# A change to a kernel

A Trainium2 kernel in Tile. Each change is traced through the code before it is run; then its result is given, and at the end why.

## The inputs

From the reference program:

~~~python
kernel_name = 'mk_prb_d1_jaxref_r4_b4dbb0'
~~~

The reference program's inputs, by name, type and shape:

~~~text
L0_attn_x: float32 [2, 1024, 512]
L0_attn_Wq: float32 [512, 512]
L0_attn_bq: float32 [512]
L0_attn_Wk: float32 [128, 512]
L0_attn_bk: float32 [128]
L0_attn_Wv: float32 [128, 512]
L0_attn_bv: float32 [128]
L0_attn_Wo: float32 [512, 512]
L0_attn_bo: float32 [512]
L0_attn_qn_w: float32 [32]
L0_attn_kn_w: float32 [32]
L0_attn_scale: float32 []
L0_ffn_W_gate: float32 [16, 512]
L0_ffn_W_qkv: float32 [1536, 512]
~~~

## The kernel

This version passes the check below. Parts that the changes do not touch are left out, as marked.

~~~python
import math
from contextlib import ExitStack
import concourse.bass as bass
import concourse.tile as tile
from concourse import mybir
from concourse._compat import with_exitstack
from concourse.masks import make_identity
F32 = mybir.dt.float32
F32R = mybir.dt.float32r
I32 = mybir.dt.int32
AF = mybir.ActivationFunctionType
ALU = mybir.AluOpType
AX = mybir.AxisListType
PSUM = bass.MemoryType.PSUM
DRAM = bass.MemoryType.DRAM
B, S, D = 2, 1024, 512
H, KV, HD = 16, 4, 32
NA = 784
WIN = 64
NBLK = B * S // 128
NSEL = 4
LN_EPS = 1e-5
RMS_EPS = 1e-8
MASK_FILL = -10000.0
# ... lines 25 to 37 stand in the diff
    def constants(self):
        nc, tc, a = self.nc, self.tc, self.a
        k = self.k = self.ctx.enter_context(tc.tile_pool(name="keep", bufs=1))
        self.dr = self.ctx.enter_context(tc.tile_pool(name="dram", bufs=1, space=DRAM))
        self.ident = k.tile([128, 128], F32, name="ident")
# ... lines 43 to 48 left out
        with tc.tile_pool(name="tmp", bufs=1) as tmp:
# ... lines 50 to 62 left out
        self.kf = k.tile([96, B * S], F32R, name="kf")
# ... lines 64 to 77 stand in the diff
        self.qf = [self.dr.tile([H * HD, B * S], F32, name=f"qf_{s}") for s in "hl"]
    def split(self, h, l, x, eng):
        self.nc.scalar.copy(h, x)
        eng.tensor_tensor(l, x, h.bitcast(F32), ALU.subtract)
    def newton_rsqrt(self, pool, out, v, shape, name):
# ... lines 83 to 86 left out
        nc.scalar.activation(y, t, AF.Exp, scale=-0.5)
# ... lines 88 to 149 stand in the diff
        s = 1
        while s < n:
            y = self.p.tile(list(x.shape), F32, tag="cs", bufs=3, name=f"{name}{s}")
            nc.vector.tensor_copy(y[:, :s], x[:, :s])
            nc.vector.tensor_tensor(y[:, s:], x[:, s:], x[:, : n - s], ALU.add)
            x, s = y, 2 * s
        return x
# ... lines 157 to 167 stand in the diff
        total = run[:, NBLK - 1, :]
        a = p.tile([128, NBLK, H], F32, bufs=1, name="rk_a")
        nc.vector.tensor_tensor(a, run, count, ALU.subtract)
        nc.vector.tensor_tensor(a, a, before, ALU.add)
        nt = p.tile([128, H, 1], F32, bufs=1, name="rk_nt")
# ... lines 173 to 181 left out
        ends = ends[:, :, 0].unsqueeze(1).broadcast_to([128, NBLK, H])
        heads = p.tile([128, 2, NBLK], F32, bufs=1, name="rk_h")
        for i, x in enumerate((self.first, self.slot)):
            nc.vector.tensor_tensor(a, ends, x.unsqueeze(2).broadcast_to([128, NBLK, H]), ALU.is_le)
# ... lines 186 to 192 stand in the diff
            self.jsel.unsqueeze(1).broadcast_to([128, NBLK, NSEL]), ALU.is_equal,
        )
        nc.vector.tensor_reduce(self.bnd[:, 5:6], own, AX.X, ALU.max)
        nc.vector.tensor_scalar(self.bnd[:, 5:6], self.bnd[:, 5:6], 1.0 / (NSEL - 0.5), None, ALU.mult)
    def scatter(self):
        nc, tc = self.nc, self.tc
        self.sc = []
        for t in range(NBLK):
            i = nc.gpsimd.indirect_dma_start(
                out=self.xs[:, :],
                out_offset=bass.IndirectOffsetOnAxis(ap=self.pos[:, t : t + 1], axis=0),
                in_=self.xg[t // 4][t % 4],
                in_offset=None,
            )
            for q in self.sc:
# ... lines 208 to 230 stand in the diff
            nc.vector.tensor_reduce(
                st[:, j % 4].rearrange("p i d -> p (i d)"), tmp.rearrange("p n d -> p d n"), AX.X, ALU.add
            )
            if j % 4 < 3:
                continue
            j0 = j - 3
            nc.scalar.dma_start(
# ... lines 238 to 249 stand in the diff
            tc.add_manual_dep(
                ld.ins, q.ins.name,
# ... lines 252 to 274 stand in the diff
                out=self.kvf[:, t].rearrange("p i d -> p (i d)"),
                out_offset=None,
                in_=self.kvs[:, :],
                in_offset=bass.IndirectOffsetOnAxis(ap=self.pos[:, t : t + 1], axis=0),
            )
    def k_stack(self, g, ks, psum, tag):
# ... lines 281 to 290 left out
        ps = psum.tile([128, 512], F32, tag=tag, name=f"kst{g}")
        for t in range(4):
            nc.tensor.transpose(
# ... lines 294 to 306 stand in the diff
        return h, l
    def small_tables(self, w):
        nc, a = self.nc, self.a
        self.ones = w.tile([128, 128], F32, name="ones")
# ... lines 311 to 319 left out
        self.upper = w.tile([128, 128], F32, name="upper")
# ... lines 321 to 325 left out
        for h in range(H):
# ... lines 327 to 347 stand in the diff
        nc.gpsimd.tensor_scalar(wv[:, 1, 0, :], qk[:, 32:64], qk[:, 64:65], None, ALU.mult)
# ... lines 349 to 360 left out
        pr = w.tile([128, 2, HD], F32, name="prw")
        nc.vector.tensor_tensor(pr, wv[:, :, 0, :], wv[:, :, 0, :], ALU.mult)
        nc.vector.tensor_tensor(pr, pr[:, :, :], pr[:, :, :], ALU.max)
        pm = w.tile([128, 2, HD // 2], F32, name="pmw")
# ... lines 365 to 383 stand in the diff
        for ts in batches:
            self.ln_blocks(self.p, [self.xg[g][t] for t in ts])
    def ln_blocks(self, p, xs):
        nc, n = self.nc, len(xs)
        st = p.tile([128, 4, 6], F32, name="bst")
# ... lines 389 to 398 left out
        for i, x in enumerate(xs):
            nc.scalar.activation(x, x, AF.Identity, bias=sh[:, i : i + 1], scale=rs[:, i : i + 1])
    def transposes_x(self, g):
        nc = self.nc
# ... lines 403 to 409 stand in the diff
                )
            sl = slice(t * 128, (t + 1) * 128)
            self.split(xh[:, :, sl], xl[:, :, sl], ps, nc.vector)
        self.xt[g] = (xh, xl)
    def product(self, out, terms):
        n = len(terms)
        for i, (lhs, rhs) in enumerate(terms):
            self.nc.tensor.matmul(out, lhsT=lhs, rhs=rhs, start=i == 0, stop=i == n - 1)
    def token_terms(self, g, t, wts, lo, n):
        xh, xl = self.xt[g]
        wh, wl = wts
        sl = slice(t * 128, (t + 1) * 128)
        r = []
        for kc in range(4):
            r += [
                (xh[:, kc, sl], wh[:, kc, lo : lo + n]),
                (xh[:, kc, sl], wl[:, kc, lo : lo + n]),
                (xl[:, kc, sl], wh[:, kc, lo : lo + n]),
            ]
        return r
    def qkv(self, g, t):
        nc, p = self.nc, self.p
# ... lines 432 to 448 stand in the diff
    def shift_v(self, g):
        nc = self.nc
        b0 = 4 * g + (0 if g % 2 else 1)
        b1 = 4 * g + 4
        nc.scalar.dma_start(self.vs[0:64, b0:b1], self.va[64:128, b0 - 1 : b1 - 1])
        nc.scalar.dma_start(self.vs[64:128, b0:b1], self.va[0:64, b0:b1])
# ... lines 455 to 457 left out
        qk = self.qk[g, t]
        eng = nc.vector if g == 3 else nc.gpsimd
        ta = p.tile([128, 20, HD], F32, tag="ta", bufs=1, name=f"ta{g}_{t}")
        tb = p.tile([128, 20, HD], F32, tag="tb", bufs=1, name=f"tb{g}_{t}")
        for i, lo, n in ((0, 0, H), (1, H, KV)):
# ... lines 463 to 472 left out
    def rms(self, g):
        nc, p = self.nc, self.p
        v = p.tile([128, 4, 20], F32, name="rmv")
        rr = self.rr[g] = p.tile([128, 4, 20], F32, tag="rr", name=f"rr{g}")
        nc.vector.tensor_scalar(v, self.ss, 1.0 / HD, RMS_EPS, ALU.mult, ALU.add)
        self.newton_rsqrt(p, rr, v, [128, 4, 20], "rm")
    def norm_qk(self, g, t):
        qk = self.qk[g, t]
# ... lines 481 to 483 left out
    def gate(self, g):
# ... lines 485 to 490 left out
        e = p.tile(sh, F32, name="ge")
# ... lines 492 to 500 left out
        nc.vector.tensor_reduce(m, e, AX.X, ALU.max)
        nc.vector.tensor_tensor(q, e, bc(m), ALU.is_ge)
# ... lines 503 to 515 stand in the diff
                    (wh[:, kc, sl], xh[:, kc, :]),
# ... lines 517 to 545 stand in the diff
        acc = p.tile([128, 4, H], F32, name="qb")
        for kc in range(4):
            t = p.tile([128, H, HD], F32, tag="sq", bufs=1, name=f"qbt{kc}")
            f = t.rearrange("p h d -> p (h d)")
# ... lines 550 to 556 stand in the diff
        nc.vector.tensor_scalar(
            self.bnd[:, 1:2], self.bnd[:, 1:2], D / (HD * SCORE_LIMIT**2), None, ALU.mult
        )
    def v_bound(self):
        nc, b = self.nc, self.bnd
        t = self.p.tile([128, 4], F32, name="vb")
        for i, v in enumerate((self.wa[0][:, :, 640:768].bitcast(F32), self.ba[:, 640:768])):
            ax = AX.X if i else AX.XY
            nc.vector.tensor_reduce(t[:, 0:1], v, ax, ALU.max)
            nc.vector.tensor_reduce(t[:, 1:2], v, ax, ALU.min)
            nc.vector.tensor_scalar(t[:, 1:2], t[:, 1:2], -1.0, None, ALU.mult)
            nc.vector.tensor_tensor(t[:, 2 + i : 3 + i], t[:, 0:1], t[:, 1:2], ALU.max)
        nc.vector.scalar_tensor_tensor(t[:, 2:3], t[:, 2:3], float(D), t[:, 3:4], ALU.mult, ALU.add)
        nc.vector.tensor_scalar(b[:, 3:4], t[:, 2:3], 1.0 / VALUE_LIMIT, None, ALU.mult)
    def decide(self):
        nc, p = self.nc, self.p
        b = self.bnd
        nc.vector.tensor_reduce(b[:, 2:3], self.kmax, AX.X, ALU.max)
        nc.vector.tensor_tensor(b[:, 1:2], b[:, 1:2], b[:, 2:3], ALU.mult)
# ... lines 576 to 628 stand in the diff
                main[i - LAG][3]()
# ... lines 630 to 642 left out
        for _, fn in fill:
# ... lines 644 to 651 left out
    def load_stack(self, dst, src, rows, cols, order):
        for i, s in enumerate(order):
            self.nc.sync.dma_start(
                dst[i * 32 : (i + 1) * 32].bitcast(F32),
                src[s][rows, cols].rearrange("(h d) t -> d h t", d=HD),
# ... lines 657 to 663 stand in the diff
            if i < len(units):
                items.append((430, units[i][0]))
            if i >= 2:
# ... lines 667 to 681 stand in the diff
                q0 = (4 * u + n) * 64
                k0 = max(0, q0 - (0 if half else 64))
# ... lines 684 to 718 left out
        def back():
            pa = box["pa"]
            if u == 0:
                self.numa = self.fnu.tile([128, 512], F32, tag="nu", name=f"na{s}_{c}")
# ... lines 723 to 737 left out
            for t in range(4):
                nc.tensor.matmul(
# ... lines 740 to 743 left out
                    rhs=pa[:, :, t, :],
                    start=c == 0 and u == 0,
                    stop=c == KV - 1 and u == 1,
# ... lines 747 to 753 stand in the diff
                self.nta.append(nt)
# ... lines 755 to 794 stand in the diff
                box["l"] = f.tile([128, 4, 512], F32R, tag="atl", bufs=1, name=f"atl{s}")
            bc = self.fsc.tile([128, 512], F32, tag="sc", name=f"bc{s}_{c}")
# ... lines 797 to 800 left out
        def oproj(t, part):
# ... lines 802 to 810 left out
                    )
# ... lines 812 to 818 stand in the diff
            nc.vector.tensor_tensor(r, r, po, ALU.add)
            self.res[s * 4 + t] = r
# ... lines 821 to 823 left out
    def ffn_units(self, s):
        b, qc = divmod(s, 2)
        return [
            self.ffn_unit(s, b, qc, c, kb, kb == 0, kb == 4 * qc + 3)
            for c in range(4)
# ... lines 829 to 835 stand in the diff
        n = 512 - q0
# ... lines 837 to 841 left out
        def begin():
            if fresh and blk // 4 not in self.stacked:
                self.stacked.add(blk // 4)
                y = f.tile([128, D], F32, tag="y", bufs=2, name=f"ks{blk}")
# ... lines 846 to 852 stand in the diff
            box["p"], box["q"] = pf, self.qsf
        def score(i):
            pf, qs = box["p"], box["q"]
            if pf[i] is None:
                pf[i] = f.tile([128, 2, 512], F32, tag="pf", bufs=PF, name=f"pf{s}_{c}_{kb}_{i}")
            if True:
                for j in range(2):
                    sc = self.fsc.tile([128, 512], F32, tag="sc", name=f"sf{s}_{c}_{kb}_{i}_{j}")
# ... lines 861 to 874 left out
        def back():
            pf = box["p"]
            if first:
                self.numf = self.fnu.tile([128, 512], F32, tag="nu", name=f"nf{s}_{c}")
# ... lines 879 to 884 left out
            for t in range(4):
                nc.tensor.matmul(
                    self.numf[32 * t : 32 * t + 32, q0:512],
                    lhsT=self.kvf[:, blk, 1, :],
                    rhs=pf[t // 2][:, t % 2, q0:512],
                    start=first,
                    stop=last,
                    skip_group_check=True,
                )
            if last:
                nt = f.tile([128, 512], F32, tag="ntf", bufs=5, name=f"ntf{s}_{c}")
                nc.scalar.copy(nt, self.numf)
                if c == 0:
                    self.ntf = []
                self.ntf.append((nt, self.acc))
                if c == 3:
# ... lines 901 to 907 stand in the diff
            for c in range(4):
# ... lines 909 to 917 left out
            ds = f.tile([128, 512], F32, tag="pf", bufs=PF, name=f"dnf{s}")
# ... lines 919 to 921 left out
            dt = self.fsc.tile([128, 4, 128], F32, tag="sc", name=f"dt{s}")
            for t in range(4):
                nc.tensor.transpose(dt[:, t, :], box["ds"][:, t * 128 : (t + 1) * 128], self.ident)
# ... lines 925 to 931 left out
            yp = self.fsc.tile([128, 512], F32, tag="sc", name=f"yp{s}_{t}")
# ... lines 933 to 956 left out
    def general(self):
        nc, tc, a = self.nc, self.tc, self.a
        N = B * S
        with ExitStack() as c:
            dr = c.enter_context(tc.tile_pool(name="gdram", bufs=1, space=DRAM))
            wp = c.enter_context(tc.tile_pool(name="gw", bufs=1))
            g = g_pool = self.g = c.enter_context(tc.tile_pool(name="g", bufs=2))
            self.gps = c.enter_context(tc.tile_pool(name="gps", bufs=2, space=PSUM))
            self.gpo = c.enter_context(tc.tile_pool(name="gpo", bufs=2, space=PSUM))
            self.dense_kv()
# ... lines 967 to 973 stand in the diff
            nc.sync.dma_start(kv_d.rearrange("(n p) i d -> p n i d", p=128), self.kvf)
# ... lines 975 to 1034 left out
    def dense_kv(self):
        nc, tc, g, a = self.nc, self.tc, self.g, self.a
        with tc.tile_pool(name="gkv", bufs=1) as wp:
            w = wp.tile([128, 4, 1024], F32, name="gkvw")
            nc.sync.dma_start(w, a["wkv"].rearrange("(c p) n -> p c n", p=128))
            for t in range(NBLK):
# ... lines 1041 to 1048 left out
                kv = self.gps.tile([128, 2, 512], F32, tag="gsc", bufs=1, name=f"gkv{t}")
                for i in range(2):
                    for kc in range(4):
                        nc.tensor.matmul(
# ... lines 1053 to 1066 stand in the diff
        sc = self.gps.tile([128, 2, 512], F32, tag="gsc", bufs=1, name=f"gsc{kind}_{qb}_{t}")
# ... lines 1068 to 1075 left out
        e = g.tile([128, S], F32, tag="ge", name=f"ge{kind}_{qb}_{t}")
# ... lines 1077 to 1104 left out
        nc.vector.tensor_scalar(o[:, t * HD : (t + 1) * HD], pv[:, :HD], m, None, ALU.mult)
@with_exitstack
# ... lines 1107 to 1124 stand in the diff
    cs = np.stack([np.repeat(cos, 2, 1), np.stack([-sin, sin], -1).reshape(S, HD)], 0).astype(f)
    cs = cs.reshape(2, 8, 128, HD).transpose(2, 0, 1, 3)
    d = {
# ... lines 1128 to 1135 stand in the diff
        "qks": np.concatenate([i["L0_attn_qn_w"], i["L0_attn_kn_w"], i["L0_attn_scale"].reshape(1)]),
        "cs": cs,
# ... lines 1138 to 1154 left out
~~~

## The check

Each version is built for the chip and then run in the instruction-level simulator with its race detector on. The run must end, and the outputs must be finite and agree with the reference within bounds. A version can fail by a data race, a semaphore race, a deadlock, NaN or inf, wrong values, a read of memory that it has not written, or a refusal by the build. The simulator fills memory that was never written with NaN and refuses most reads of bytes that still belong to an earlier tile. Tile gives a tile its slot at its first write; tiles of one tag take their slots in the order in which the code first writes them, while other ready work may be reordered; a deadlock over slots is found when the kernel is built.

## Change 1, to the kernel above

~~~diff
--- before.py
+++ after.py
@@ -25,13 +25,21 @@
 INV_SQRT_HD = 1.0 / math.sqrt(HD)
 SCORE_LIMIT = 60.0
 VALUE_LIMIT = 1e6
-ORDER = [1, 3, 0, 2]
+ORDER = [1, 0, 3, 2]
 LAG = 2
-TAIL = 4
-HEAD = 12
+TAIL = 6
+EARLY = 2400
+LEAD = 16000
+PER_TILE = 1500
+GAP = 9000
+BY_VECTOR = (1, 0)
 FILL_BY = 0.95
 PF = 5
 T2 = 16
+ACC = 4
+RES = 6
+DECIDE = 24
+QKB = 5
 class Fused:
     def __init__(self, ctx, tc, a):
         self.ctx, self.tc, self.nc, self.a = ctx, tc, tc.nc, a
@@ -64,14 +72,14 @@
         self.kvf = k.tile([128, NBLK, 2, HD], F32, name="kvf")
         self.va = k.tile([128, NBLK, KV * HD], F32, name="va")
         self.vs = k.tile([128, NBLK, KV * HD], F32, name="vs")
-        self.qs0 = k.tile([96, 4, 512], F32R, name="qs0")
-        self.ka0 = k.tile([96, 1, 576], F32R, name="ka0")
-        self.nstack = 1
         self.bo = k.tile([128, D], F32, name="bo")
         self.oh = k.tile([128, NBLK, H], F32, name="oh")
         self.top = k.tile([128, NBLK], F32, name="top")
         self.pos = k.tile([128, NBLK], I32, name="pos")
         self.flag = k.tile([1, 1], I32, name="flag")
+        self.bnd = k.tile([128, 8], F32, name="bnd")
+        self.kmax = k.tile([128, NBLK], F32, name="kmax")
+        self.vmax = k.tile([128, NBLK], F32, name="vmax")
         self.xs = self.dr.tile([B * S, D], F32, name="xs")
         self.kvs = self.dr.tile([B * S, 2 * HD], F32, name="kvs")
         self.qa = [self.dr.tile([(H + KV) * HD, B * S], F32, name=f"qa_{s}") for s in "hl"]
@@ -88,62 +96,107 @@
         nc.vector.scalar_tensor_tensor(t, v, -0.5, y, ALU.mult, ALU.mult)
         nc.vector.tensor_tensor(t, t, y, ALU.mult)
         nc.vector.scalar_tensor_tensor(out, t, 1.5, y, ALU.add, ALU.mult)
-    def projections(self):
-        nc, tc, a = self.nc, self.tc, self.a
+    def pool(self, stack, name, side, space=None, bufs=1):
+        kw = {"space": space} if space else {}
+        return stack.enter_context(
+            self.tc.tile_pool(name=name, side=side, reuse_waits="tile", bufs=bufs, **kw)
+        )
+    def run(self):
+        nc, tc = self.nc, self.tc
         nc.scalar.preload_act_table_set("natural_log_exp_and_others")
         with ExitStack() as c:
-            w = c.enter_context(tc.tile_pool(name="wts", bufs=1))
-            self.p = c.enter_context(tc.tile_pool(name="work", bufs=2))
-            self.ps = c.enter_context(tc.tile_pool(name="ps", bufs=3, space=PSUM))
-            self.pt = c.enter_context(tc.tile_pool(name="pt", bufs=2, space=PSUM))
-            self.xg, self.xt, self.qk, self.rr = {}, {}, {}, {}
-            self.load_x(0)
-            self.wa = self.weights(w, self.p, "wa", NA, nc.vector)
-            self.small_tables(w)
-            self.ln(0, [[0], [1], [2], [3]])
-            self.transposes_x(0)
-            self.load_x(1)
-            self.wq = self.weights(w, self.p, "wq", D, nc.gpsimd)
-            for g in range(4):
-                if g < 2:
-                    self.load_x(g + 2)
-                for t in range(4):
-                    self.qkv(g, t)
-                    if t > 0 and g < 3:
-                        self.rope(g, t - 1)
-                    if t == 1 and g > 0:
-                        self.queries_out(g - 1)
-                self.gate(g)
-                if g < 3:
-                    self.rope(g, 3)
-                    self.ln(g + 1)
-                else:
-                    self.rank()
-                    self.scatter()
-                self.shift_v(g)
-                self.rms(g)
-                if g < 2:
-                    self.ffn_q(g, 0)
-                    self.transposes_x(g + 1)
-                    self.ffn_q(g, 2)
-                elif g == 2:
-                    self.transposes_x(3)
-            self.ffn_q(2, 0)
-            self.ffn_q(2, 2)
-            self.ffn_q(3, 0)
+            self.fsc = self.pool(c, "fsc", None, PSUM, 5)
+            self.fnu = self.pool(c, "fnu", None, PSUM, 2)
+            self.fmi = self.pool(c, "fmi", None, PSUM, 1)
+            tok, work, wa = ExitStack(), ExitStack(), ExitStack()
+            self.tk = self.pool(tok, "tok", "right")
+            self.p = self.pool(work, "work", "right", bufs=2)
+            self.w = self.pool(work, "wts", "right")
+            self.projections(self.pool(wa, "wa", "right"))
+            wa.close()
+            with tc.manual_schedule(engines={mybir.EngineType.PE}):
+                self.mix(c, tok, work)
+    def projections(self, wa):
+        w = self.w
+        self.xg, self.xt, self.qk, self.rr = {}, {}, {}, {}
+        self.load_x(0)
+        self.wa = self.weights(wa, self.tk, "wa", NA, self.nc.vector, "t2", T2)
+        self.small_tables(w)
+        self.ln(0, [[0], [1], [2], [3]])
+        self.transposes_x(0)
+        self.load_x(1)
+        self.wq = self.weights(w, self.tk, "wq", D, self.nc.gpsimd, "t2", T2)
+        for g in range(4):
+            if g < 2:
+                self.load_x(g + 2)
             for t in range(4):
-                self.rope(3, t)
-            self.q_bound()
-            self.v_bound()
-            self.attn_stacks(ORDER[0], 0, 0, early=True)
-            self.selected_kv()
-            self.decide()
-            self.queries_out(3)
-            self.ffn_q(3, 2)
+                self.qkv(g, t)
+                if t > 0 and g < 3:
+                    self.rope(g, t - 1)
+                if t == 1 and g > 0:
+                    self.queries_out(g - 1)
+            self.shift_v(g)
+            if g == 3:
+                self.v_bound()
+                break
+            self.gate(g)
+            self.rope(g, 3)
+            self.ln(g + 1)
+            self.rms(g)
+            self.ffn_q(g, (0, 1))
+            self.transposes_x(g + 1)
+            self.ffn_q(g, (2, 3))
+    def mix(self, c, tok, work):
+        nc, tc = self.nc, self.tc
+        self.res, self.ys, self.stacked, self.open = {}, {}, set(), False
+        self.fill = []
+        for n, s in enumerate(ORDER):
+            at = self.attn_items(s)
+            mi = self.proj_items(ORDER[n - 1]) if n else []
+            k = 4
+            self.fill += at[:k]
+            while k < len(at) or mi:
+                self.fill += mi[:1] + at[k : k + 1]
+                mi, k = mi[1:], k + 1
+        self.fill += [(6000, lambda: None)] + self.proj_items(ORDER[-1])
+        self.l1 = self.pool(c, "l1", "left", bufs=2)
+        self.ffn_q(3, (0,))
+        self.gate(3)
+        self.rank()
+        self.scatter()
+        wkv = self.a["wkv"].rearrange("(c p) n -> p c n", p=128)
+        self.wkv = []
+        for i in range(2):
+            self.wkv.append(self.l1.tile([128, 2, 1024], F32, tag="w8", name=f"wkv{i}"))
+            nc.scalar.dma_start(self.wkv[i], wkv[:, 2 * i : 2 * i + 2])
+        self.rms(3)
+        for t in range(4):
+            self.rope(3, t)
+        self.ffn_q(3, (1, 2))
+        self.consume(EARLY)
+        self.ffn_q(3, (3,))
+        self.queries_out(3)
+        self.q_bound()
+        work.close()
+        self.l2 = self.pool(c, "l2", "left")
+        self.wo_h, self.wo_l = self.weights(self.l2, self.l2, "wo", D, nc.vector, "stage", 2)
+        self.consume(LEAD)
+        self.selected_kv()
+        for g in range(4):
+            self.gather(g)
+        tok.close()
+        self.l3 = self.pool(c, "l3", "left")
+        self.consume(GAP)
+        self.interleave()
+    def consume(self, ns):
+        while ns > 0 and self.fill:
+            cost, fn = self.fill.pop(0)
+            fn()
+            ns -= cost
     def queries_out(self, g):
         for t in range(4):
             self.norm_qk(g, t)
-        for hc in (0, 2, 4):
+        for hc in range(5):
             self.transposes_qk(g, hc)
     def cumsum(self, x, n, name):
         nc = self.nc
@@ -157,11 +210,11 @@
     def rank(self):
         nc, p = self.nc, self.p
         ohf = self.oh.rearrange("p t h -> p (t h)")
-        ps = self.ps.tile([128, 1024], F32, tag="pj", name="rk")
-        nc.tensor.matmul(ps[:, 0:256], lhsT=self.upper, rhs=ohf, start=True, stop=True)
-        nc.tensor.matmul(ps[:, 512:768], lhsT=self.ones, rhs=ohf, start=True, stop=True)
-        before = ps[:, 0:256].rearrange("p (t h) -> p t h", h=H)
-        count = ps[:, 512:768].rearrange("p (t h) -> p t h", h=H)
+        ps = self.fsc.tile([128, 2, 256], F32, tag="sc", name="rk")
+        nc.tensor.matmul(ps[:, 0], lhsT=self.upper, rhs=ohf, start=True, stop=True)
+        nc.tensor.matmul(ps[:, 1], lhsT=self.ones, rhs=ohf, start=True, stop=True)
+        before = ps[:, 0].rearrange("p (t h) -> p t h", h=H)
+        count = ps[:, 1].rearrange("p (t h) -> p t h", h=H)
         c0 = p.tile([128, NBLK, H], F32, tag="cs", bufs=3, name="rk_n")
         nc.vector.tensor_copy(c0, count)
         run = self.cumsum(c0, NBLK, "rk_c")
@@ -186,7 +239,7 @@
             nc.vector.tensor_reduce(heads[:, i], a, AX.X, ALU.add)
         lo, own = heads[:, 0], heads[:, 1]
         nc.vector.tensor_scalar(lo, lo, float(H - NSEL), None, ALU.min)
-        nc.vector.tensor_scalar(self.hid, lo, 128.0, self.part, ALU.mult, ALU.add)
+        nc.vector.tensor_copy(self.hid, lo)
         nc.vector.tensor_tensor(own, own, lo, ALU.subtract)
         nc.vector.tensor_tensor(
             self.sel4, own.unsqueeze(2).broadcast_to([128, NBLK, NSEL]),
@@ -208,23 +261,30 @@
                 tc.declare_no_dep(i.ins, q.ins, reason="distinct rows")
             self.sc.append(i)
     def selected_kv(self):
-        nc, p = self.nc, self.p
+        nc, p = self.nc, self.tk
         tiles = []
         for j in range(NBLK + 2):
             if j < NBLK:
                 tiles.append(self.sorted_tile(j))
+            self.consume(PER_TILE)
             if j < 2:
                 continue
             j -= 2
-            xt, wt = tiles[j]
+            xt = tiles[j]
             if j % 4 == 0:
-                st = p.tile([128, 4, 2, HD], F32, tag="st", name=f"skvs{j}")
-            kv = self.pt.tile([128, NSEL, 2 * HD], F32, tag="tr", name=f"skv{j}")
+                st = p.tile([128, 4, 2, HD], F32, tag="st", bufs=2, name=f"skvs{j}")
+            first = nc.values_load(
+                self.hid[0:1, j : j + 1], engines=[mybir.EngineType.PE], min_val=0, max_val=H - NSEL,
+                skip_runtime_bounds_check_because="clamped to this range by rank()",
+            )
+            kv = self.fsc.tile([128, NSEL, 2 * HD], F32, tag="sc", name=f"skv{j}")
             for kc in range(4):
                 nc.tensor.matmul(
-                    kv, lhsT=xt[:, kc, :], rhs=wt[:, :, kc, :], start=kc == 0, stop=kc == 3
-                )
-            tmp = p.tile([128, NSEL, 2 * HD], F32, tag="stq", name=f"skt{j}")
+                    kv.rearrange("p n d -> p (n d)"), lhsT=xt[:, kc, :],
+                    rhs=self.wkv[kc // 2][:, kc % 2, bass.ds(first * (2 * HD), NSEL * 2 * HD)],
+                    start=kc == 0, stop=kc == 3,
+                )
+            tmp = p.tile([128, NSEL, 2 * HD], F32, tag="stq", bufs=2, name=f"skt{j}")
             nc.vector.tensor_tensor(
                 tmp, kv, self.sel4[:, j].unsqueeze(2).broadcast_to([128, NSEL, 2 * HD]), ALU.mult
             )
@@ -238,12 +298,12 @@
                 self.kvs[j0 * 128 : (j0 + 4) * 128, :].rearrange("(n p) d -> p n d", p=128),
                 st.rearrange("p n i d -> p n (i d)"),
             )
-            sq = p.tile([128, 4, 2, HD], F32, tag="stq", name=f"skq{j}")
+            sq = p.tile([128, 4, 2, HD], F32, tag="stq", bufs=2, name=f"skq{j}")
             nc.vector.tensor_tensor(sq, st, st, ALU.mult)
             nc.vector.tensor_reduce(self.kmax[:, j0 : j0 + 4], sq[:, :, 0, :], AX.X, ALU.add)
             nc.vector.tensor_reduce(self.vmax[:, j0 : j0 + 4], sq[:, :, 1, :], AX.X, ALU.max)
     def sorted_tile(self, j):
-        nc, tc, p = self.nc, self.tc, self.p
+        nc, tc, p = self.nc, self.tc, self.tk
         xs = p.tile([128, D], F32, tag="t2", bufs=T2, name=f"xs{j}")
         ld = nc.sync.dma_start(xs, self.xs[j * 128 : (j + 1) * 128, :])
         for q in self.sc:
@@ -252,23 +312,12 @@
                 mybir.DependencyInfo(mybir.DependencyClass.Sync, mybir.DependencyReason.DATA),
                 reason="slots filled",
             )
-        if j % 2 == 0:
-            self.wt = p.tile(
-                [128, 2, NSEL, 4, 2 * HD], F32, tag="xh" if j % 4 else "xl", name=f"wt{j}"
-            )
-        wt = self.wt[:, j % 2]
-        nc.gpsimd.indirect_dma_start(
-            out=wt.rearrange("p n c d -> p (n c d)"),
-            out_offset=None,
-            in_=self.a["wkv4"],
-            in_offset=bass.IndirectOffsetOnAxis(ap=self.hid[:, j : j + 1], axis=0),
-        )
-        ps = self.ps.tile([128, 4, 128], F32, tag="pj", name=f"xst{j}")
+        ps = self.fsc.tile([128, 4, 128], F32, tag="sc", name=f"xst{j}")
         for kc in range(4):
             nc.tensor.transpose(ps[:, kc, :], xs[:, kc * 128 : (kc + 1) * 128], self.ident)
         xt = p.tile([128, 4, 128], F32, tag="t2", bufs=T2, name=f"xsT{j}")
         nc.scalar.copy(xt, ps)
-        return xt, wt
+        return xt
     def gather(self, g):
         for t in range(4 * g, 4 * g + 4):
             self.nc.gpsimd.indirect_dma_start(
@@ -294,13 +343,13 @@
                 ps[:96, t * 128 : (t + 1) * 128], ks[:, t].rearrange("p i d -> p (i d)"), self.ident
             )
         nc.vector.tensor_copy(self.kf[:, g * 512 : (g + 1) * 512], ps[:96, :])
-    def weights(self, pool, stage, name, n, eng, tag="t2"):
+    def weights(self, pool, stage, name, n, eng, tag, bufs):
         h = pool.tile([128, 4, n], F32R, bufs=1, name=f"{name}_h")
         l = pool.tile([128, 4, n], F32R, bufs=1, name=f"{name}_l")
         for kc in range(4):
             for lo in range(0, n, 512):
                 sl = slice(lo, min(n, lo + 512))
-                raw = stage.tile([128, 512], F32, tag=tag, bufs=T2 if tag == "t2" else PF, name=f"{name}_r{kc}_{lo}")
+                raw = stage.tile([128, 512], F32, tag=tag, bufs=bufs, name=f"{name}_r{kc}_{lo}")
                 raw = raw[:, : sl.stop - lo]
                 self.nc.sync.dma_start(raw, self.a[name][kc * 128 : (kc + 1) * 128, sl])
                 self.split(h[:, kc, sl], l[:, kc, sl], raw, eng)
@@ -327,21 +376,20 @@
             nc.gpsimd.memset(self.hrev[:, h : h + 1], float(H - h))
         self.slot = w.tile([128, NBLK], F32, name="slot")
         self.first = w.tile([128, NBLK], F32, name="first")
-        self.part = w.tile([128, 1], F32, name="part")
-        for t, pat, ch in ((self.slot, [[128, NBLK]], 1), (self.first, [[128, NBLK]], 0), (self.part, [[0, 1]], 1)):
+        for t, pat, ch in ((self.slot, [[128, NBLK]], 1), (self.first, [[128, NBLK]], 0)):
             nc.gpsimd.iota(
                 t, pattern=pat, base=0, channel_multiplier=ch, allow_small_or_imprecise_dtypes=True
             )
         self.jsel = w.tile([128, NSEL], F32, name="jsel")
         for j in range(NSEL):
             nc.gpsimd.memset(self.jsel[:, j : j + 1], float(j))
-        self.sel4 = w.tile([128, NBLK, NSEL], F32, name="sel4")
+        self.sel4 = self.tk.tile([128, NBLK, NSEL], F32, name="sel4")
         self.ba = w.tile([128, 768], F32, name="ba")
         nc.scalar.dma_start(self.ba, a["ba"].partition_broadcast(128))
         nc.scalar.dma_start(self.bo, a["bo"].partition_broadcast(128))
         qk = w.tile([128, 65], F32, name="qkw")
         nc.scalar.dma_start(qk, a["qks"].partition_broadcast(128))
-        cs = w.tile([128, 2, 8, HD], F32, name="cs")
+        cs = self.p.tile([128, 2, 8, HD], F32, tag="ta", bufs=1, name="cs")
         nc.scalar.dma_start(cs, a["cs"])
         wv = w.tile([128, 2, 2, HD], F32, name="wv")
         nc.gpsimd.tensor_copy(wv[:, 0, 0, :], qk[:, 0:32])
@@ -365,19 +413,16 @@
         nc.vector.tensor_tensor(pm, pr[:, :, 0::2], pr[:, :, 1::2], ALU.max)
         pp = w.tile([128, HD // 2], F32, name="ppw")
         nc.vector.tensor_tensor(pp, pm[:, 0, :], pm[:, 1, :], ALU.mult)
-        self.bnd = w.tile([128, 8], F32, name="bnd")
         nc.vector.tensor_reduce(self.bnd[:, 0:1], pp, AX.X, ALU.max)
         nc.vector.tensor_scalar(
             self.bnd[:, 0:1], self.bnd[:, 0:1], (32.0 / SCORE_LIMIT) ** 2, None, ALU.mult
         )
-        self.kmax = w.tile([128, NBLK], F32, name="kmax")
-        self.vmax = w.tile([128, NBLK], F32, name="vmax")
-        self.hid = w.tile([128, NBLK], I32, name="hid")
+        self.hid = self.tk.tile([128, NBLK], I32, name="hid")
     def load_x(self, g):
         nc, a = self.nc, self.a
         self.xg[g] = []
         for t in range(4 * g, 4 * g + 4):
-            xg = self.p.tile([128, D], F32, tag="t2", bufs=T2, name=f"xg{t}")
+            xg = self.tk.tile([128, D], F32, tag="t2", bufs=T2, name=f"xg{t}")
             nc.sync.dma_start(xg, a["x"][t * 128 : (t + 1) * 128, :])
             self.xg[g].append(xg)
     def ln(self, g, batches=((0, 1, 2, 3),)):
@@ -403,7 +448,7 @@
         xh = self.p.tile([128, 4, 512], F32R, tag="xh", name=f"xh{g}")
         xl = self.p.tile([128, 4, 512], F32R, tag="xl", name=f"xl{g}")
         for t in range(4):
-            ps = self.pt.tile([128, 4, 128], F32, tag="tr", name=f"xt{g}_{t}")
+            ps = self.fnu.tile([128, 4, 128], F32, tag="nu", name=f"xt{g}_{t}")
             for kc in range(4):
                 nc.tensor.transpose(
                     ps[:, kc, :], self.xg[g][t][:, kc * 128 : (kc + 1) * 128], self.ident
@@ -432,17 +477,17 @@
         if t == 0:
             self.ss = p.tile([128, 4, 20], F32, tag="ss", name=f"ss{g}")
             self.gl = p.tile([128, 4, H], F32, tag="gl", name=f"gl{g}")
-        ps = self.ps.tile([128, 1024], F32, tag="pj", name=f"qkv{g}_{t}")
-        self.product(ps[:, 0:512], self.token_terms(g, t, self.wa, 0, 512))
-        self.product(ps[:, 512:NA], self.token_terms(g, t, self.wa, 512, NA - 512))
-        nc.vector.tensor_copy(self.gl[:, t, :], ps[:, 768:NA])
-        qk = p.tile([128, 20, HD], F32, tag="qk", bufs=6, name=f"qk{g}_{t}")
+        pr = self.fsc.tile([128, NA - 512], F32, tag="sc", name=f"kvg{g}_{t}")
+        self.product(pr, self.token_terms(g, t, self.wa, 512, NA - 512))
+        pq = self.fsc.tile([128, 512], F32, tag="sc", name=f"qp{g}_{t}")
+        self.product(pq, self.token_terms(g, t, self.wa, 0, 512))
+        qk = p.tile([128, 20, HD], F32, tag="qk", bufs=QKB, name=f"qk{g}_{t}")
+        qf = qk.rearrange("p h d -> p (h d)")
         self.qk[g, t] = qk
-        nc.vector.tensor_tensor(
-            qk, ps[:, 0:640].rearrange("p (h d) -> p h d", d=HD),
-            self.ba[:, 0:640].rearrange("p (h d) -> p h d", d=HD), ALU.add,
-        )
-        nc.vector.tensor_tensor(self.va[:, 4 * g + t, :], ps[:, 640:768], self.ba[:, 640:768], ALU.add)
+        nc.vector.tensor_copy(self.gl[:, t, :], pr[:, 256:272])
+        nc.vector.tensor_tensor(qf[:, 512:640], pr[:, 0:128], self.ba[:, 512:640], ALU.add)
+        nc.vector.tensor_tensor(self.va[:, 4 * g + t, :], pr[:, 128:256], self.ba[:, 640:768], ALU.add)
+        nc.vector.tensor_tensor(qf[:, 0:512], pq, self.ba[:, 0:512], ALU.add)
         sq = p.tile([128, 20, HD], F32, tag="sq", bufs=1, name=f"sq{g}_{t}")
         nc.scalar.activation(sq, qk, AF.Square)
         nc.vector.tensor_reduce(self.ss[:, t, :], sq, AX.X, ALU.add)
@@ -503,13 +548,12 @@
         nc.vector.tensor_tensor(q, q, self.hrev.unsqueeze(1).broadcast_to(sh), ALU.mult)
         nc.vector.tensor_reduce(s, q, AX.X, ALU.max)
         nc.vector.tensor_tensor(self.oh[:, ts, :], q, bc(s), ALU.is_equal)
-    def ffn_q(self, g, hc):
-        nc, p = self.nc, self.p
+    def ffn_q(self, g, chunks):
         xh, xl = self.xt[g]
         wh, wl = self.wq
-        ps = self.ps.tile([128, 2, 512], F32, tag="pj", name=f"fq{g}_{hc}")
-        for i in range(2):
-            sl = slice((hc + i) * 128, (hc + i + 1) * 128)
+        for c in chunks:
+            ps = self.fsc.tile([128, 512], F32, tag="sc", name=f"fq{g}_{c}")
+            sl = slice(c * 128, (c + 1) * 128)
             terms = []
             for kc in range(4):
                 terms += [
@@ -517,29 +561,25 @@
                     (wl[:, kc, sl], xh[:, kc, :]),
                     (wh[:, kc, sl], xl[:, kc, :]),
                 ]
-            self.product(ps[:, i, :], terms)
-        self.stage_out(ps, self.qf, hc, 2, g)
-    def stage_out(self, ps, dst, hc, n, g):
-        nc = self.nc
-        for i in range(n):
-            h = self.p.tile([128, 512], F32R, tag="soh", name=f"soh{g}_{hc}_{i}")
-            l = self.p.tile([128, 512], F32R, tag="sol", name=f"sol{g}_{hc}_{i}")
-            self.split(h, l, ps[:, i, :], nc.vector)
-            r, t = slice((hc + i) * 128, (hc + i + 1) * 128), slice(g * 512, (g + 1) * 512)
-            nc.sync.dma_start(dst[0][r, t], h.bitcast(F32))
-            nc.sync.dma_start(dst[1][r, t], l.bitcast(F32))
-    def transposes_qk(self, g, hc):
-        nc = self.nc
-        n = 2 if hc < 4 else 1
-        ps = self.ps.tile([128, 2, 512], F32, tag="pj", name=f"tqk{g}_{hc}")
-        for i in range(n):
-            for t in range(4):
-                nc.tensor.transpose(
-                    ps[:, i, t * 128 : (t + 1) * 128],
-                    self.qk[g, t].rearrange("p h d -> p (h d)")[:, (hc + i) * 128 : (hc + i + 1) * 128],
-                    self.ident,
-                )
-        self.stage_out(ps[:, :n, :], self.qa, hc, n, g)
+            self.product(ps, terms)
+            self.stage_out(ps, self.qf, c, g)
+    def stage_out(self, ps, dst, c, g):
+        nc, n = self.nc, dst[0].name
+        h = self.p.tile([128, 512], F32R, tag="soh", name=f"{n}h{g}_{c}")
+        l = self.p.tile([128, 512], F32R, tag="sol", name=f"{n}l{g}_{c}")
+        self.split(h, l, ps, nc.vector)
+        r, t = slice(c * 128, (c + 1) * 128), slice(g * 512, (g + 1) * 512)
+        nc.sync.dma_start(dst[0][r, t], h.bitcast(F32))
+        nc.sync.dma_start(dst[1][r, t], l.bitcast(F32))
+    def transposes_qk(self, g, c):
+        ps = self.fsc.tile([128, 512], F32, tag="sc", name=f"tqk{g}_{c}")
+        for t in range(4):
+            self.nc.tensor.transpose(
+                ps[:, t * 128 : (t + 1) * 128],
+                self.qk[g, t].rearrange("p h d -> p (h d)")[:, c * 128 : (c + 1) * 128],
+                self.ident,
+            )
+        self.stage_out(ps, self.qa, c, g)
     def q_bound(self):
         nc, p = self.nc, self.p
         wh, wl = self.wq
@@ -550,7 +590,7 @@
             nc.gpsimd.tensor_tensor(f, wh[:, kc, :].bitcast(F32), wl[:, kc, :].bitcast(F32), ALU.add)
             nc.scalar.activation(t, t, AF.Square)
             nc.vector.tensor_reduce(acc[:, kc, :], t, AX.X, ALU.add)
-        ps = self.pt.tile([128, 512], F32, tag="tr", name="qbp")
+        ps = self.fsc.tile([128, 512], F32, tag="sc", name="qbp")
         for kc in range(4):
             nc.tensor.matmul(ps[:, :H], lhsT=self.ones, rhs=acc[:, kc, :], start=kc == 0, stop=kc == 3)
         nc.vector.tensor_reduce(self.bnd[:, 1:2], ps[:, :H], AX.X, ALU.max)
@@ -576,53 +616,25 @@
         nc.vector.tensor_copy(b[:, 2:3], b[:, 1:2])
         nc.vector.tensor_reduce(b[:, 4:5], self.vmax, AX.X, ALU.max)
         nc.vector.tensor_scalar(b[:, 4:5], b[:, 4:5], 1.0 / VALUE_LIMIT**2, None, ALU.mult)
-        r = p.tile([128, 1], F32, name="bmax")
+        r = self.k.tile([128, 1], F32, name="bmax")
         nc.vector.tensor_reduce(r, b[:, 0:6], AX.X, ALU.max)
-        ps = self.pt.tile([128, 512], F32, tag="tr", name="bmp")
+        ps = self.fsc.tile([128, 512], F32, tag="sc", name="bmp")
         nc.tensor.transpose(ps[:1, :128], r, self.ident)
-        m = p.tile([1, 1], F32, name="bmm")
+        m = self.k.tile([1, 1], F32, name="bmm")
         nc.vector.tensor_reduce(m, ps[:1, :128], AX.X, ALU.max)
         nc.vector.tensor_scalar(self.flag, m, 0.98, None, ALU.is_le)
-    def fast(self):
-        nc, tc, a = self.nc, self.tc, self.a
-        with ExitStack() as c:
-            self.f = c.enter_context(tc.tile_pool(name="f", reuse_waits="tile", bufs=2))
-            self.fsc = c.enter_context(tc.tile_pool(name="fsc", reuse_waits="tile", bufs=5, space=PSUM))
-            self.fnu = c.enter_context(tc.tile_pool(name="fnu", reuse_waits="tile", bufs=2, space=PSUM))
-            self.fmi = c.enter_context(tc.tile_pool(name="fmi", reuse_waits="tile", bufs=1, space=PSUM))
-            self.res, self.ys, self.stacked = {}, {}, set()
-            for g in (0, 1, 2, 3):
-                self.gather(g)
-            with tc.manual_schedule(engines={mybir.EngineType.PE}):
-                self.interleave()
     def interleave(self):
         main = [u for s in ORDER for u in self.ffn_units(s)]
-        fill = []
-        for n, s in enumerate(ORDER):
-            at = self.attn_items(s)
-            mi = self.proj_items(ORDER[n - 1]) if n else []
-            k = 4
-            fill += at[:k]
-            while k < len(at) or mi:
-                fill += mi[:1] + at[k : k + 1]
-                mi, k = mi[1:], k + 1
-        fill += [(6000, lambda: None)] + self.proj_items(ORDER[-1])
-        fill, tail = fill[:-TAIL], fill[-TAIL:]
+        fill, tail = self.fill[:-TAIL], self.fill[-TAIL:]
         total = sum(c for c, _ in fill) / FILL_BY
         work = sum(u[0] for u in main)
         due = {}
         self.due = lambda n, fn: due.setdefault(self.now + n, []).append(fn)
         done = spent = 0.0
-        self.now = 0
-        for _ in range(HEAD):
-            cost, fn = fill.pop(0)
-            fn()
-            total -= cost / FILL_BY
-        self.open = False
         for i in range(len(main) + LAG):
             self.now = i
-            if i == 8:
-                self.wo_h, self.wo_l = self.weights(self.f, self.f, "wo", D, self.nc.vector, "pf")
+            if i == DECIDE:
+                self.decide()
             if i < len(main):
                 main[i][1]()
             if i >= LAG:
@@ -657,7 +669,7 @@
             )
     def attn_items(self, s):
         units = [
-            self.attn_unit(s, *divmod(s, 2), c, u, s == ORDER[0]) for c in range(KV) for u in range(2)
+            self.attn_unit(s, *divmod(s, 2), c, u, s in BY_VECTOR) for c in range(KV) for u in range(2)
         ]
         items = []
         for i in range(len(units) + 2):
@@ -667,15 +679,13 @@
                 items.append((1160, units[i - 2][1]))
         return items
     def attn_unit(self, s, b, half, c, u, by_vector=False):
-        nc, f = self.nc, self.f
+        nc = self.nc
         box = {}
         head = half == 0 and u == 0
         def front():
-            if s == ORDER[0] and c == 0:
-                qs, ka = self.qs0[:, :, u * 256 : u * 256 + 256], self.ka0
-            else:
-                qs, ka = self.attn_stacks(s, c, u)
-            pa = f.tile([128, 4, 4, 64], F32, tag="pa", bufs=3, name=f"pa{s}_{c}_{u}")
+            f = self.l1
+            qs, ka = self.attn_stacks(s, c, u)
+            pa = f.tile([128, 4, 4, 64], F32, tag="pa", bufs=2, name=f"pa{s}_{c}_{u}")
             for n in range(4):
                 if n % 2 == 0:
                     sc = self.fsc.tile([128, 2, 256], F32, tag="sc", name=f"sa{s}_{c}_{u}_{n}")
@@ -747,7 +757,7 @@
                     skip_group_check=True,
                 )
             if u == 1:
-                nt = f.tile([128, 512], F32, tag="nta", bufs=4, name=f"nta{s}_{c}")
+                nt = self.l2.tile([128, 512], F32, tag="nta", bufs=4, name=f"nta{s}_{c}")
                 nc.scalar.copy(nt, self.numa)
                 if c == 0:
                     self.nta = []
@@ -755,40 +765,36 @@
                 if c == KV - 1:
                     self.attn_end(s, self.dena, self.nta)
         return front, back
-    def attn_stacks(self, s, c, u, early=False):
+    def attn_stacks(self, s, c, u):
         if u == 0:
             k0, k1 = s * 512 - (64 if s % 2 else 0), s * 512 + 512
-            self.ka = self.ka0 if early else self.f.tile([96, 1, 576], F32R, tag="ka", name=f"ka{s}_{c}")
+            self.ka = self.l1.tile([96, 1, 576], F32R, tag="ka", name=f"ka{s}_{c}")
             self.load_stack(
                 self.ka[:, :, : k1 - k0], self.qa, slice((H + c) * HD, (H + c + 1) * HD), slice(k0, k1), (0, 1, 0)
             )
-        n = 512 if early else 256
         q0 = s * 512 + u * 256
-        qs = self.qs0 if early else self.f.tile([96, 4, 256], F32R, tag="qsa", bufs=3, name=f"qsa{s}_{c}_{u}")
-        self.load_stack(qs, self.qa, slice(c * 128, (c + 1) * 128), slice(q0, q0 + n), (0, 0, 1))
+        qs = self.l1.tile([96, 4, 256], F32R, tag="qsa", name=f"qsa{s}_{c}_{u}")
+        self.load_stack(qs, self.qa, slice(c * 128, (c + 1) * 128), slice(q0, q0 + 256), (0, 0, 1))
         return qs, self.ka
     def ffn_stack(self, s, c):
-        self.nstack += 1
-        if self.nstack % 2:
-            qs = self.qs0
-        else:
-            qs = self.f.tile([96, 4, 512], F32R, tag="qsf", bufs=1, name=f"qsf{s}_{c}")
+        qs = self.l1.tile([96, 4, 512], F32R, tag="w8", name=f"qsf{s}_{c}")
         self.load_stack(
             qs, self.qf, slice(c * 128, (c + 1) * 128), slice(s * 512, (s + 1) * 512), (0, 0, 1)
         )
         return qs
     def attn_end(self, s, den, nta):
-        nc, f = self.nc, self.f
-        rec = f.tile([128, 512], F32, tag="pf", bufs=PF, name=f"rec{s}")
-        r = f.tile([128, 2, 512], F32R, tag="pf", bufs=PF, name=f"rhl{s}")
+        nc, f = self.nc, self.l2
+        rec = f.tile([128, 512], F32, tag="rec", name=f"rec{s}")
+        r = f.tile([128, 2, 512], F32R, tag="rhl", name=f"rhl{s}")
         rh, rl = r[:, 0], r[:, 1]
         nc.vector.reciprocal(rec, den)
         self.split(rh, rl, rec, nc.vector)
         self.norm = nta, rh, rl
     def proj_items(self, s):
-        nc, f = self.nc, self.f
+        nc = self.nc
         box = {}
         def scale(c):
+            f = self.l2
             nta, rh, rl = self.norm
             if c == 0:
                 box["h"] = f.tile([128, 4, 512], F32R, tag="ath", bufs=1, name=f"ath{s}")
@@ -812,7 +818,7 @@
             self.open = part == 0
             if part == 0:
                 return
-            r = f.tile([128, D], F32, tag="res", bufs=5, name=f"res{s}_{t}")
+            r = self.l2.tile([128, D], F32, tag="res", bufs=RES, name=f"res{s}_{t}")
             row = (s * 4 + t) * 128
             nc.sync.dma_start(r, self.a["x"][row : row + 128, :])
             nc.gpsimd.tensor_tensor(r, r, self.bo, ALU.add)
@@ -829,7 +835,7 @@
             for kb in range(4 * qc + 4)
         ]
     def ffn_unit(self, s, b, qc, c, kb, first, last):
-        nc, f = self.nc, self.f
+        nc, f = self.nc, self.l3
         blk = b * 8 + kb
         q0 = max(0, kb - 4 * qc) * 128
         fresh = c == 0 and kb % 4 == 0
@@ -846,7 +852,7 @@
                 self.k_stack(blk // 4, y, self.fsc, "sc")
             if first:
                 self.qsf = self.ffn_stack(s, c)
-                pf = f.tile([128, 4, 512], F32, tag="acc", bufs=5, name=f"acc{s}_{c}")
+                pf = f.tile([128, 4, 512], F32, tag="acc", bufs=ACC, name=f"acc{s}_{c}")
                 pf = [pf[:, 0:2], pf[:, 2:4]]
             else:
                 pf = [None, None]
@@ -901,7 +907,7 @@
                     self.ffn_end(s, self.ntf)
         return 4 * 2 * 1.75 * n / 4 + 100, lambda: front(0), lambda: front(1), back
     def ffn_end(self, s, ntf):
-        nc, f = self.nc, self.f
+        nc, f = self.nc, self.l3
         box = {}
         def den():
             dn = self.fsc.tile([128, 512], F32, tag="sc", name=f"df{s}")
@@ -967,7 +973,7 @@
             for n in range(4):
                 ks = g_pool.tile([128, D], F32, tag="gx", name=f"ks{n}")
                 self.k_stack(n, ks, self.gps, "gt")
-            wo_h, wo_l = self.weights(wp, g, "wo", D, nc.vector, "gwst")
+            wo_h, wo_l = self.weights(wp, g, "wo", D, nc.vector, "gwst", 2)
             v_d = dr.tile([N, KV * HD], F32, name="v_d")
             nc.sync.dma_start(v_d.rearrange("(n p) d -> p n d", p=128), self.va)
             kv_d = dr.tile([N, 2, HD], F32, name="kv_d")
@@ -1053,14 +1059,15 @@
                             kv[:, i, :], lhsT=xt[:, kc, :], rhs=w[:, kc, i * 512 : (i + 1) * 512],
                             start=kc == 0, stop=kc == 3,
                         )
-                tmp = g.tile([128, 2, H, HD], F32, tag="ge", name=f"gkm{t}")
+                tmp = g.tile([128, 2, 8, 2 * HD], F32, tag="ge", name=f"gkm{t}")
                 for i in range(2):
                     nc.vector.tensor_tensor(
-                        tmp[:, i], kv[:, i, :].rearrange("p (h d) -> p h d", d=HD),
-                        self.oh[:, t].unsqueeze(2).broadcast_to([128, H, HD]), ALU.mult,
+                        tmp[:, i], kv[:, i, :].rearrange("p (h d) -> p h d", d=2 * HD),
+                        self.oh[:, t, i * 8 : i * 8 + 8].unsqueeze(2).broadcast_to([128, 8, 2 * HD]), ALU.mult,
                     )
                 nc.vector.tensor_reduce(
-                    self.kvf[:, t], tmp.rearrange("p i h d -> p i d h"), AX.X, ALU.add
+                    self.kvf[:, t].rearrange("p i d -> p (i d)"),
+                    tmp.rearrange("p i h d -> p d (i h)"), AX.X, ALU.add,
                 )
     def general_head(self, kind, qb, t, qs, ks, vs, o):
         nc, g = self.nc, self.g
@@ -1107,18 +1114,14 @@
 def fused_kernel(ctx: ExitStack, tc: tile.TileContext, **a):
     m = Fused(ctx, tc, a)
     m.constants()
-    m.projections()
+    m.run()
     fits = tc.nc.values_load(m.flag[0:1, 0:1], min_val=0, max_val=1)
-    with tc.If(fits == 1) as cmp:
-        m.fast()
-    with cmp.Else():
+    with tc.If(fits == 0):
         m.general()
 def host_layout(i):
     import numpy as np
     f = np.float32
     wqkv = i["L0_ffn_W_qkv"]
-    wkv = wqkv[D:].reshape(2, H, HD, 4, 128).transpose(1, 4, 3, 0, 2).reshape(H, 128, 8 * HD)
-    wkv4 = np.stack([wkv[n : n + H - NSEL + 1] for n in range(NSEL)], 2)
     inv = (f(1.0) / np.power(f(10000.0), np.arange(0, HD, 2, dtype=f) / f(HD))).astype(f)
     fr = np.arange(S, dtype=f)[:, None] * inv[None, :]
     cos, sin = np.cos(fr), np.sin(fr)
@@ -1128,8 +1131,7 @@
         "x": i["L0_attn_x"].reshape(B * S, D),
         "wa": np.concatenate([i["L0_attn_Wq"], i["L0_attn_Wk"], i["L0_attn_Wv"], i["L0_ffn_W_gate"]], 0).T,
         "wq": wqkv[:D].T,
-        "wkv4": wkv4.reshape((H - NSEL + 1) * 128, NSEL * 8 * HD),
-        "wkv": wqkv[D:].T,
+        "wkv": wqkv[D:].reshape(2, H, HD, D).transpose(3, 1, 0, 2).reshape(D, 2 * H * HD),
         "wo": i["L0_attn_Wo"].T,
         "ba": np.concatenate([i["L0_attn_bq"], i["L0_attn_bk"], i["L0_attn_bv"]]),
         "bo": i["L0_attn_bo"],
~~~

### Trace

1. The diff, hunk by hunk.
- Constants: ORDER becomes [1,0,3,2]; new EARLY, LEAD, PER_TILE, GAP, ACC=4, RES=6, QKB=5.
- `constants`: qs0/ka0 go; bnd, kmax, vmax move to the keep pool.
- `run`/`projections`/`mix`/`consume`: one PSUM layout (fsc 5, fnu 2, fmi 1); right pools tok, work, wts, wa; left pools l1, l2, l3; `mix` runs under `manual_schedule` for PE.
- `rank`: one bank `[128, 2, 256]`; hid holds the plain head number.
- `selected_kv`: PE register `first`, dynamic slice of wkv.
- `weights`: explicit tag and bufs. `small_tables`: cs uses tag "ta".
- `qkv`, `ffn_q`, `stage_out`, `transposes_qk`: one-bank tiles of tag "sc".
- `decide`: moved to i == 24. `interleave`: uses what remains of `self.fill`.
- Attention: pa 3→2, qsa 3→2 bufs. res 5→6, acc 5→4.
- `dense_kv` and the host layout: wkv columns ordered head, k/v, d. Entry: `If(fits == 0)`.

2. PSUM. Are there enough banks? 5+2+1 = 8 banks. Each sc tile is at most 512 fp32: pr is 272 wide, kv 256, rk 512. It fits exactly.

3. `rank`. The second start=True matmul clears the written bits of the bank that holds ps[:, 0]. Each product is a single matmul that accumulates no further, and the PSUM page of the Trainium skill says that bits are cleared and data kept. The values survive.

4. `selected_kv` indexing. The largest `first` is min(lo, 12) = 12, and 12*64 + 256 = 1024, the row's end. The host's transpose(3,1,0,2) gives column h*64 + i*32 + d, which matches `[128, NSEL, 2 * HD]`. hid is copied from lo in rank before any `values_load`. wkv[kc//2][:, kc%2] picks chunk kc. The indices are right.

5. `dense_kv`. Half i holds heads 8i..8i+7, multiplied by `self.oh[:, t, i * 8 : i * 8 + 8]`. The view "p d (i h)" merges i of stride 512 with h of stride 64, and 8*64 = 512, so it is legal and sums all 16 heads.

6. QKB=5. qk of (g+1,1) is the sixth live tile, while `queries_out(g)` comes after it in the code. Projections lie outside the manual schedule, so the transposes of group g may run while the add into the sixth tile waits. Its pr and pq hold two sc banks and three remain for tqk. There is no cycle.

7. pa at 2 bufs. front(2) comes before back(0), so pa2 waits for a reader that PE issues later. PE itself only fills two sc banks and goes on to back(0). This works when two sc banks are free at that point.

8. Is l2 read before it exists? EARLY=2400 with items 430, 430, 430, 1160: after three items 1110 remains, and the fourth leaves -50. Those are front 0, 1, 2 and back 0. back 0 has u=0 and does not touch `self.l2`. Closed by `if u == 1:`.

9. Pool lifetimes. ones, upper, jsel and wq are last used in rank, ffn_q(3,(3,)) and q_bound, all before `work.close()`. hid and sel4 are in tok, closed after the gathers. `decide` allocates from `self.k`. All outlive their readers. Space: the keep pool has left-out parts, so the total cannot be formed.

10. w8 at 2 bufs: wkv0 and wkv1, then qsf tiles. PE has issued all wkv readers in selected_kv before the first qsf reader, so the slots come free.

11. res: how many are live at once? `res` has RES=6 slots, four tiles per s. Each is kept in `self.res[s * 4 + t]` for the ffn output of the same s; the printed lines of proj_items show no other reader. The ffn of s=1 is main units 0..31, so its outputs come after unit 31's back, issued at i=33.

12. How far is the fill by then? One s of attention costs 8*430 + 8*1160 = 12720. The proj costs are left out. Twelve 512-column products per token tile plus the scales suggest about 12000 per s. The fill is then: attention 1 to 12.7k, attention 0 with proj 1 to about 37k, attention 3 with proj 0 to about 62k. Before interleave the code calls `consume` with 2400 + 16000 + 18*1500 + 9000 = 54400.

13. Correction to step 12: consume tests `while ns > 0`, so each call overshoots by part of an item, and there are 18 calls of 1500. The true amount is above 60000. All or nearly all of proj 0 is issued before unit 0 of the ffn, which means six to eight res tiles with no ffn output yet. The main work is about 138k, of which s=1 is about 50k, so roughly another third of the remaining fill is issued before i=33. The seventh and eighth res are then wanted before any is released, and proj 3 may want more.

14. What does a missing res slot block? `nc.vector.tensor_tensor(r, r, po, ALU.add)` cannot run, so po stays in its bank. po's pool is in left-out lines. dena accumulates from c=0,u=0 to c=KV-1,u=1 across the interleaved proj items, and fnu serves numa and numf, so fsc is the likely home. Two waiting po tiles leave three of five sc banks.

15. acc at ACC=4. The four acc tiles of s=1 are kept in `self.ntf.append((nt, self.acc))` until `den`, which ffn_end creates in unit 31's back at i=33. Unit 32 is issued at i=32. Its four score tiles exponentiate into a fifth acc, which has no slot until den's matmuls, later in PE order. Those four scores therefore hold four sc banks. PE is in manual order and cannot skip ahead.

16. The two together: 4 banks for unit 32 and 2 for the waiting po tiles is 6, against 5. PE stops at a score of unit 32; den, which would free acc, and the outputs, which would free res, are behind it. Even without waiting po tiles, an attention front between unit 32 and den needs two banks until back(i-2) (step 7): 4 + 2 = 6 again. In the version before, ACC=5 gave unit 32 its slot, and the fill at that point was near 43k, so no more than four or five res tiles were live.

17. Weighing. Arithmetic, layouts and lifetimes close. What remains is a wait cycle over res, acc and sc slots under the fixed PE order, which the build would find. It rests on left-out proj costs and on po's pool, so it is likely and not certain. The forecast is a deadlock over slots.

Verdict before the run: it deadlocks (chance of passing: 42 in 100).

### Result

The version deadlocked.

~~~text
DeadlockException: Deadlock detected!
Tile res0_2_3403 (needed by I-3404, InstDMACopy from kernel.py::823) is waiting for a slot of tag 'res' of pool 'l2' (bufs=6); all of that tag's slots are held by res0_0_3224, res0_1_3328, res1_0_2584, res1_1_2683, res1_2_2780, res1_3_2881.
Tile qsf1_3_4360 (needed by I-4361, InstDMACopy from kernel.py::666) is waiting for a slot of tag 'w8' of pool 'l1' (bufs=2); all of that tag's slots are held by qsf1_1_3923, qsf1_2_4127.
Tile pa2_2_1_3998 (needed by I-4002, InstActivation from kernel.py::702) is waiting for a slot of tag 'pa' of pool 'l1' (bufs=2); all of that tag's slots are held by pa2_1_1_3651, pa2_2_0_3746.
Tile sf1_1_3_0_0_4010 (needed by I-4011, InstMatmult from kernel.py::867) is waiting for a slot of tag 'sc' of pool 'fsc' (bufs=5); all of that tag's slots are held by po0_2_3364, po0_3_3497, po3_0_3946, sa2_2_1_0_3999, sa2_2_1_2_4003.
If the tiles on a line above must be live at the same time, raise bufs= for their tag or give some of them another tag.
  line 1153, in kernel: with tile.TileContext(nc, schedule_with_timeline_sim=True) as tc:
~~~

## Trying a fix

Steps 11 to 14 found it: `res0_2` lacks a `res` slot, so `po0_2` and `po0_3` keep their `sc` banks; with `po3_0`, `sa2_2_1_0` and `sa2_2_1_2` they hold all five against `sf1_1_3_0_0`, already in unit 11. The lead must shrink; step 15's `ACC` slot must return, with space found for it.

~~~diff
--- before.py
+++ after.py
@@ -30,13 +30,13 @@
 TAIL = 6
 EARLY = 2400
-LEAD = 16000
-PER_TILE = 1500
-GAP = 9000
+LEAD = 7000
+PER_TILE = 400
+GAP = 1000
 BY_VECTOR = (1, 0)
 FILL_BY = 0.95
 PF = 5
 T2 = 16
-ACC = 4
-RES = 6
+ACC = 5
+RES = 7
 DECIDE = 24
 QKB = 5
@@ -180,5 +180,5 @@
         work.close()
         self.l2 = self.pool(c, "l2", "left")
-        self.wo_h, self.wo_l = self.weights(self.l2, self.l2, "wo", D, nc.vector, "stage", 2)
+        self.wo_h, self.wo_l = self.weights(self.l2, self.l2, "wo", D, nc.vector, "nta", 4)
         self.consume(LEAD)
         self.selected_kv()
~~~

The early fill falls to roughly 28000, so by i=35 about six or seven `res` tiles should be live, against seven slots. Unit 32 gets its own `acc`. The new slots cost 10240 bytes; staging `wo` in `nta` returns 4096, leaving the printed tiles near the earlier kernel's total. The risks are the left-out proj costs and `pa` at two slots, which lets a front hold two `sc` banks beside an open `po`. Chance of passing: 64 in 100.

The patched version passed the check.

The run confirms that a shorter lead, `ACC = 5` and `RES = 7` together remove the deadlock in the check; the patched version was not run on a chip. The staging of `wo` in `nta` ran with them. It cures the fault and gives up part of the early fill: the budgets passed to `consume` before `interleave` fall from 54400 to 17600. "The lead must shrink" is too strong: enough `res` slots might also serve. "step 15's `ACC` slot must return" is unproven, since no hunk ran alone. The 28000 rests partly on left-out proj costs.

## Why change 1 failed

The deciding rule comes from the check: a tile takes its slot at its first write and waits while all slots of its tag are held. Under the manual PE order, a PE instruction that would lead to the release of a slot cannot pass an earlier PE instruction that waits. The four `res1` tiles wait for the ffn outputs of s=1, which come after unit 31's back and so stand behind the waiting score of unit 11. Before the change, `HEAD = 12` ran only twelve fill items ahead of the ffn units, so few output tiles were live before the first ffn outputs released theirs.

On a chip. The build stops while the instructions are being ordered, so no program exists and nothing reaches a chip.

The trace in hindsight. The forecast of a deadlock was right. Steps 11 to 14 decided it.
- Step 16 is false in "PE stops at a score of unit 32": `sf1_1_3_0_0` is s=1, c=1, kb=3, with eight kb per c, so it belongs to unit 8+3 = 11. No acc tile appears in the message.
- Step 16 counted 4+2 = 6; the message shows three po and two sa tiles, with a sixth tile wanted.
- Step 13's "seventh and eighth" holds in kind, since `res0_2` is the seventh; `po3_0`, which belongs to a ninth res, bears out its "proj 3 may want more".
- Step 7's "This works when two sc banks are free at that point" is too weak a condition: front 5 got its two banks, but a score of the ffn stands in PE order before back 3 and needs another.

Steps 12 and 16 rest on guessed proj costs, and so does the earlier fill of "near 43k". The message settles that po lives in fsc. The doubt of step 15 about a fifth acc was never tested by itself; the patched version has `ACC = 5`.

To carry over. When filler work is interleaved into a fixed PE order, count for each tag the tiles wanted before their releasing instruction, and add up the PSUM banks held by results whose destination tile has no slot, at each point and not only at the end of a group.
